# A change to a kernel

A Trainium2 kernel in Tile. Each change is traced through the code before it is run; then its result is given, and at the end why.

## The inputs

The reference program's inputs, by name, type and shape:

~~~text
L0_attn_hidden_states: float32 [32, 256, 128]
L0_attn_rel_pos: float32 [1]
L0_attn_Wq: float32 [128, 128]
L0_attn_Wk: float32 [128, 128]
L0_attn_Wv: float32 [128, 128]
L0_attn_Wo: float32 [128, 128]
L0_ffn_w_router: float32 [16, 128]
L0_ffn_gate_up_proj: float32 [16, 128, 512]
L0_ffn_down_proj: float32 [16, 256, 128]
L0_ffn_w_gate: float32 [256, 128]
L0_ffn_w_up: float32 [256, 128]
L0_ffn_w_down: float32 [128, 256]
L1_attn_Wq: float32 [128, 128]
L1_attn_bq: float32 [128]
L1_attn_Wk: float32 [128, 128]
L1_attn_bk: float32 [128]
L1_attn_Wv: float32 [128, 128]
L1_attn_bv: float32 [128]
L1_attn_Wo: float32 [128, 128]
L1_attn_bo: float32 [128]
L1_ffn_attention_mask: float32 [4, 1, 512, 512]
L1_ffn_position_ids: int32 [4, 512]
L1_ffn_router_w: float32 [128, 1]
L1_ffn_router_b: float32 [1]
L1_ffn_wq: float32 [128, 128]
L1_ffn_wk: float32 [128, 128]
L1_ffn_wv: float32 [128, 128]
L1_ffn_wo: float32 [128, 128]
L1_ffn_w1: float32 [128, 512]
L1_ffn_w2: float32 [512, 128]
L1_ffn_ln1: float32 [128]
L1_ffn_ln2: float32 [128]
~~~

## The kernel

This version passes the check below. Parts that the changes do not touch are left out, as marked.

~~~python
from contextlib import ExitStack, nullcontext
import numpy as np
import concourse.bass as bass
import concourse.tile as tile
from concourse import mybir
from concourse.bass import ds, ts
from concourse.masks import make_identity
from concourse._compat import with_exitstack
F32 = mybir.dt.float32
F32R = mybir.dt.float32r
I32 = mybir.dt.int32
U32 = mybir.dt.uint32
AF = mybir.ActivationFunctionType
ALU = mybir.AluOpType
AX = mybir.AxisListType
PSUM = bass.MemoryType.PSUM
DRAM = bass.MemoryType.DRAM
P = 128
B, L, DM = 32, 256, 128
NT = L // P
NTOK = B * L
NTT = NTOK // P
H0 = 8
H1 = 16
HD1 = DM // H1
E, FE = 16, 256
NSLOT = NTOK // P + E - 1
KTOP = 32
KC = KTOP - 1
NB_MASK = 4
GB = 4
NG = B // GB
F2 = 512
NFC = F2 // P
_COLS = [
# ... lines 36 to 39 left out
COL = {}
# ... lines 41 to 44 left out
NCOL = _at
# ... lines 46 to 72 left out
MAGIC = 12582912.0
INV2PI = float(1.0 / (2.0 * np.pi))
PI_A = 6.28125
PI_B = float(np.round((2.0 * np.pi - PI_A) * 2.0**20) / 2.0**20)
PI_C = float(2.0 * np.pi - PI_A - PI_B)
PI_MAX = 3.1415925
LOW = -3.0e38
class InOrder:
    def __init__(self, tc, engine):
        self.tc, self.engine, self.last = tc, engine, None
    def __getattr__(self, name):
        call = getattr(self.engine, name)
        def traced(*args, **kwargs):
            made = call(*args, **kwargs)
            ins = getattr(made, "ins", None)
            if ins is not None:
                if self.last is not None:
                    self.tc.add_manual_dep(ins, self.last.name, ORDER, reason="program order")
                self.last = ins
            return made
        return traced
class Engines:
    def __init__(self, tc, names):
        for name in ("tensor", "vector", "scalar", "gpsimd", "sync"):
            engine = getattr(tc.nc, name)
            setattr(self, name, InOrder(tc, engine) if name in names else engine)
ENG = ("tensor",)
ORDER = mybir.DependencyInfo(mybir.DependencyClass.NoSync, mybir.DependencyReason.SCHED_ONLY)
@with_exitstack
def seq_preln_kernel(ctx: ExitStack, tc: tile.TileContext, a: dict, out: bass.AP):
    nc = tc.nc
    const = ctx.enter_context(tc.tile_pool(name="const", bufs=1))
    keep = ctx.enter_context(tc.tile_pool(name="keep", bufs=1))
    dram = ctx.enter_context(tc.tile_pool(name="dram", bufs=1, space=DRAM))
    def loaded(name, src, shape, pool=const, eng=None):
        t = pool.tile(shape, F32, tag=name, name=name)
        (eng or nc.sync).dma_start(t, src)
        return t
    def fill(tag, shape, value):
        t = const.tile(shape, F32, tag=tag, name=tag)
        nc.gpsimd.memset(t, value)
        return t
    x = []
    for b in range(B):
        x.append(keep.tile([P, NT, DM], F32, tag=f"x{b}", name=f"x{b}"))
    def load_x(b):
        nc.sync.dma_start(x[b], a["x"][b].rearrange("(t p) d -> p t d", p=P))
    load_x(0)
    csts = [loaded("cst", a["cst"][:, :NCOL1], [P, NCOL1], eng=nc.scalar)]
    load_x(1)
    def col(name):
        at, n = COL[name]
        return csts[0][:, at : at + n] if at < NCOL1 else csts[1][:, at - NCOL1 : at - NCOL1 + n]
    ident = const.tile([P, P], F32, tag="ident", name="ident")
    make_identity(nc, ident)
    ones = fill("ones", [P, P], 1.0)
    neghalf = fill("neghalf", [P, 16], -0.5)
    def rsqrt(pool, src, eps, scale=None, dst=None):
        n = src.shape[1]
        ve = pool.tile([P, n], F32, tag=f"ve{n}", name="ve")
        if scale is None:
            nc.vector.tensor_scalar(ve, src, eps, None, ALU.add)
        else:
            nc.vector.tensor_scalar(ve, src, scale, eps, ALU.mult, ALU.add)
        rs = pool.tile([P, n], F32, tag=f"rs{n}", name="rs") if dst is None else dst
        nc.gpsimd.tensor_tensor(rs, ve, neghalf[:, :n], ALU.pow)
        return rs
    def normalised(dst, xb, mv, rs):
        for t in range(NT):
            nc.vector.tensor_scalar(
                dst[:, t, :], xb[:, t, :], mv[:, t, 0:1], rs[:, t : t + 1], ALU.subtract, ALU.mult
            )
    def layernorm(pool, xb, mv=None, rs=None):
        st = pool.tile([P, NT, 6], F32, tag="ln_st", name="ln_st")
        if mv is None:
            mv = pool.tile([P, NT, 2], F32, tag="ln_mv", name="ln_mv")
        for t in range(NT):
            nc.vector.bn_stats(st[:, t, :], xb[:, t, :])
            nc.vector.bn_aggr(mv[:, t, :], st[:, t, :])
        rs = rsqrt(pool, mv[:, :, 1], 1e-5, dst=rs)
        xh = pool.tile([P, NT, DM], F32, tag="ln_xh", name="ln_xh")
        normalised(xh, xb, mv, rs)
        return xh
    def transposed(pool, psum, src, tag):
        n = src.shape[1]
        pt = psum.tile([P, n, P], F32, tag="mm", name="pt")
        for t in range(n):
            nc.tensor.transpose(pt[:, t, :], src[:, t, :], ident)
        dst = pool.tile([P, n, P], F32, tag=tag, name=tag)
        nc.scalar.copy(dst, pt)
        return dst
    def flat(t):
        return t.rearrange("p a b -> p (a b)")
    x_d = dram.tile([NTOK, DM], F32, tag="x_d", name="x_d")
    y_d = dram.tile([NSLOT * P, DM], F32, tag="y_d", name="y_d")
    slot_i = keep.tile([P, NTT], I32, tag="slot_i", name="slot_i")
    with ExitStack() as layer0:
        wpool = layer0.enter_context(tc.tile_pool(name="w_l0", bufs=1))
        csts.append(loaded("cst0", a["cst"][:, NCOL1:], [P, NCOL - NCOL1], wpool, nc.scalar))
        wq0, wk0, wv0, wo0 = (loaded(n, a[n], [P, P], wpool, nc.scalar) for n in ("wq0", "wk0", "wv0", "wo0"))
        decay = wpool.tile([P, H0, 3 * P], F32, tag="decay", name="decay")
# ... lines 174 to 180 left out
        egu = wpool.tile([P, E, 2 * FE], F32, tag="egu", name="egu")
        edn = wpool.tile([P, E, 2, DM], F32, tag="edn", name="edn")
# ... lines 183 to 187 left out
        logits = wpool.tile([P, NTT, E], F32, tag="logits", name="logits")
        with ExitStack() as phase:
            pa = phase.enter_context(tc.tile_pool(name="pa", bufs=2))
            pa3 = phase.enter_context(tc.tile_pool(name="pa3", bufs=3))
            mm = phase.enter_context(tc.tile_pool(name="mm_a", bufs=3, space=PSUM))
            ps_s = phase.enter_context(tc.tile_pool(name="s_a", bufs=3, space=PSUM))
            ps_o = phase.enter_context(tc.tile_pool(name="o_a", bufs=2, space=PSUM))
            def retention(b):
                xh = layernorm(pa, x[b])
                xT = flat(transposed(pa, mm, xh, "xT"))
                pq = mm.tile([P, L], F32, tag="mm", name="pq")
                nc.tensor.matmul(pq, wq0, xT, start=True, stop=True)
                qT = pa.tile([P, L], F32, tag="qT", name="qT")
                nc.scalar.copy(qT, pq)
                qm = pa.tile([P, H0, L], F32, tag="qm", name="qm")
# ... lines 203 to 208 left out
                pk = mm.tile([P, L], F32, tag="mm", name="pk")
                nc.tensor.matmul(pk, wk0, xT, start=True, stop=True)
                kT = pa.tile([P, L], F32, tag="kT", name="kT")
                nc.scalar.copy(kT, pk)
                pv = mm.tile([P, NT, DM], F32, tag="mm", name="pv")
                for t in range(NT):
                    nc.tensor.matmul(pv[:, t, :], xT[:, ts(t, P)], wv0, start=True, stop=True)
                vm = pa.tile([P, NT, 2, DM], F32, tag="vm", name="vm")
# ... lines 217 to 223 left out
                po = ps_o.tile([P, L], F32, tag="o", name="po")
                for g in range(H0 // 2):
                    ws = []
                    for j in range(2):
                        h = 2 * g + j
                        s = ps_s.tile([P, 512], F32, tag="s", name="s")
                        nc.tensor.matmul(s[:, 0:L], kT[:, 0:P], qm[:, h, :], start=True, stop=True)
                        nc.tensor.matmul(s[:, L : L + P], kT[:, P:L], qm[:, h, P:L], start=True, stop=True)
                        w = pa3.tile([P, 3 * P], F32, tag="w", name="w")
# ... lines 233 to 238 left out
                oT = pa.tile([P, NT, P], F32, tag="oT", name="oT")
                nc.scalar.copy(flat(oT), po)
                py = mm.tile([P, NT, DM], F32, tag="mm", name="py")
# ... lines 242 to 244 left out
            def shared_expert(b):
# ... lines 246 to 248 left out
                pl = mm.tile([P, NT, E], F32, tag="mm", name="pl")
# ... lines 250 to 252 left out
                pg = mm.tile([P, 2, L], F32, tag="mm", name="pg")
                for c in range(2):
                    nc.tensor.matmul(pg[:, c, :], wg[:, ts(c, P)], flat(xT), start=True, stop=True)
                sg = pa.tile([P, 2, L], F32, tag="sg", name="sg")
                nc.scalar.activation(sg, pg, AF.Silu)
                pu = mm.tile([P, 2, L], F32, tag="mm", name="pu")
                for c in range(2):
                    nc.tensor.matmul(pu[:, c, :], wu[:, ts(c, P)], flat(xT), start=True, stop=True)
                h = pa.tile([P, 2, L], F32, tag="h", name="h")
                nc.vector.tensor_tensor(h, sg, pu, ALU.mult)
                py = mm.tile([P, NT, DM], F32, tag="mm", name="py2")
# ... lines 264 to 274 left out
        slot_tok = wpool.tile([P, NSLOT], I32, tag="slot_tok", name="slot_tok")
        slot_sc = wpool.tile([P, NSLOT], F32, tag="slot_sc", name="slot_sc")
        tile_e = wpool.tile([P, NSLOT], I32, tag="tile_e", name="tile_e")
        with ExitStack() as phase:
            pr = phase.enter_context(tc.tile_pool(name="pr", bufs=1))
            pr3 = phase.enter_context(tc.tile_pool(name="pr3", bufs=4))
            ps_r = phase.enter_context(tc.tile_pool(name="ps_r", bufs=1, space=PSUM))
            def big(tag):
                return pr.tile([P, NTT, E], F32, tag=tag, name=tag)
            def row(tag, n=NTT, dt=F32):
                return pr.tile([P, n], dt, tag=tag, name=tag)
            def over_e(t):
                return t.unsqueeze(2).to_broadcast([P, NTT, E])
            def over_t(t):
                return t.unsqueeze(1).to_broadcast([P, NTT, E])
# ... lines 290 to 300 left out
            p_in = ps_r.tile([P, NTT, E], F32, tag="p_in", name="p_in")
            p_all = ps_r.tile([P, NTT, E], F32, tag="p_all", name="p_all")
# ... lines 303 to 323 left out
            tiles = row("tiles", E)
# ... lines 325 to 347 left out
            past = pr.tile([P, NSLOT, E], F32, tag="past", name="past")
# ... lines 349 to 358 left out
            p_inv = ps_r.tile([P, 2, NSLOT], F32, tag="p_inv", name="p_inv")
            for t in range(NTT):
                rows = pr3.tile([P, P], F32, tag="rows", name="rows")
                nc.vector.tensor_scalar(rows, col("iota")[:, :P], rq[:, t : t + 1], None, ALU.is_equal)
                cols = pr3.tile([P, 2, NSLOT], F32, tag="cols", name="cols")
# ... lines 364 to 371 left out
        with ExitStack() as phase:
            pe = phase.enter_context(tc.tile_pool(name="pe", bufs=3))
            pe_in = phase.enter_context(tc.tile_pool(name="pe_in", bufs=8))
            mm = phase.enter_context(tc.tile_pool(name="mm_e", bufs=4, space=PSUM))
            ps_h = phase.enter_context(tc.tile_pool(name="h_e", bufs=2, space=PSUM))
            done = []
            for t in range(NSLOT):
                with tc.issue_after(done[t - 4]) if t >= 4 else nullcontext():
                    e = nc.tensor.value_load(tile_e[0:1, t : t + 1], min_val=0, max_val=E - 1)
                xg = pe_in.tile([P, DM], F32, tag="xg", name="xg")
# ... lines 382 to 385 left out
                xs = pe.tile([P, 1, DM], F32, tag="xs", name="xs")
                nc.vector.tensor_scalar(xs[:, 0, :], xg, slot_sc[:, t : t + 1], None, ALU.mult)
                xT = transposed(pe, mm, xs, "exT")
                ph = ps_h.tile([P, 2 * FE], F32, tag="ph", name="ph")
# ... lines 390 to 392 left out
                sg = pe.tile([P, FE], F32, tag="esg", name="esg")
                nc.scalar.activation(sg, ph[:, :FE], AF.Silu)
                h = pe.tile([P, 2, P], F32, tag="eh", name="eh")
                nc.vector.tensor_tensor(flat(h), sg, ph[:, FE:], ALU.mult)
                hT = transposed(pe, mm, h, "ehT")
                py = mm.tile([P, DM], F32, tag="mm", name="epy")
# ... lines 399 to 404 left out
                y = pe.tile([P, DM], F32, tag="ey", name="ey")
                nc.vector.tensor_copy(y, py)
                nc.sync.dma_start(y_d[ts(t, P), :], y)
    with ExitStack() as layer1:
        wpool = layer1.enter_context(tc.tile_pool(name="w_l1", bufs=1))
        wq1, wk1, wv1, wo1 = (loaded(n, a[n], [P, P], wpool) for n in ("wq1", "wk1", "wv1", "wo1"))
# ... lines 411 to 419 left out
        pos_i = wpool.tile([P, NB_MASK * NT], I32, tag="pos_i", name="pos_i")
        nc.sync.dma_start(pos_i, a["pos"])
        NP = NB_MASK * NT
        trig_d = dram.tile([NB_MASK * L, 12], F32, tag="trig_d", name="trig_d")
        with tc.tile_pool(name="pt", bufs=1) as pt:
            pos_f = pt.tile([P, NP], F32, tag="pos_f", name="pos_f")
            nc.vector.tensor_copy(pos_f, pos_i)
            ang, turns, red = (pt.tile([P, NP, 8], F32, tag=n, name=n) for n in ("ang", "turns", "red"))
            def per_pos(name):
                return col(name).unsqueeze(1).to_broadcast([P, NP, 8])
# ... lines 430 to 439 left out
            sc = pt.tile([P, NP, 8], F32, tag="sincos", name="sincos")
            nc.scalar.activation(sc, red, AF.Sin)
            trig = pt.tile([P, NP, 12], F32, tag="trig", name="trig")
            nc.vector.tensor_copy(trig[:, :, 0:4], sc[:, :, 4:8])
            nc.vector.tensor_scalar(trig[:, :, 4:8], sc[:, :, 0:4], -1.0, None, ALU.mult)
            nc.vector.tensor_copy(trig[:, :, 8:12], sc[:, :, 0:4])
            nc.sync.dma_start(trig_d.rearrange("(m p) c -> p m c", p=P), trig)
        pz = layer1.enter_context(tc.tile_pool(name="pz", bufs=1))
        pc = layer1.enter_context(tc.tile_pool(name="pc", bufs=2))
        pd = layer1.enter_context(tc.tile_pool(name="pd", bufs=1))
        ps_s = layer1.enter_context(tc.tile_pool(name="s_c", bufs=3, space=PSUM))
        mm = layer1.enter_context(tc.tile_pool(name="mm_c", bufs=1, space=PSUM))
        ps_o = layer1.enter_context(tc.tile_pool(name="o_c", bufs=1, space=PSUM))
        NKZ = 4
        kzs, vps, mzs, wsels = [], [], [], []
        for i in range(NKZ):
            kz = pz.tile([P, 4, 4, L], F32R, tag=f"kz{i}", name=f"kz{i}")
            nc.gpsimd.memset(kz.bitcast(F32), 0.0)
            nc.vector.tensor_copy(
                kz[96:P].rearrange("p j g t -> p (j g) t"),
                col("hot")[96:P].unsqueeze(2).to_broadcast([32, H1, L]),
            )
            kzs.append(kz)
        for i in range(2):
            vp = pz.tile([P, 32, 2, 32], F32, tag=f"vp{i}", name=f"vp{i}")
            nc.gpsimd.memset(vp, 0.0)
            for ab in range(2):
                nc.gpsimd.memset(vp[:, :, ab, 16 * ab + 8 : 16 * ab + 9], 1.0)
            vps.append(vp)
            mz = pz.tile([P, NT, P], F32R, tag=f"mz{i}", name=f"mz{i}")
            nc.gpsimd.memset(mz.bitcast(F32), 0.0)
            mzs.append(mz)
            w = pz.tile([P, H1, KTOP], F32, tag=f"wsel{i}", name=f"wsel{i}")
            nc.gpsimd.memset(w[:, :, KC:], 0.0)
            wsels.append(w)
        bo2 = pz.tile([P, DM], F32, tag="bo2", name="bo2")
        bvr = pz.tile([P, P], F32, tag="bvr", name="bvr")
        nc.vector.tensor_copy(bvr, bv1.to_broadcast([P, P]))
        pb = mm.tile([P, DM], F32, tag="mm", name="pb")
        nc.tensor.matmul(pb, bvr, wo1, start=True, stop=True)
        nc.vector.tensor_tensor(bo2, pb, bo1, ALU.add)
        mv2 = wpool.tile([P, NTT, 2], F32, tag="mv2", name="mv2")
        rs2 = wpool.tile([P, NTT], F32, tag="rs2", name="rs2")
        wcol = wpool.tile([P, NTT], F32, tag="wcol", name="wcol")
        up = wpool.tile([P, NTT], F32, tag="up", name="up")
        off = wpool.tile([P, NTT], F32, tag="off", name="off")
        st = [{} for _ in range(B // 2)]
        plan = []
        def put(slot, order, what, *args):
            plan.append((slot, order, len(plan), what, args))
        def gather(p):
            d = st[p]
            d["yg"] = pc.tile([P, 4, DM], F32, tag="yg", name="yg", bufs=1)
            for i in range(4):
                nc.gpsimd.indirect_dma_start(
                    out=d["yg"][:, i, :], out_offset=None, in_=y_d,
                    in_offset=bass.IndirectOffsetOnAxis(ap=slot_i[:, 4 * p + i : 4 * p + i + 1], axis=0),
                )
        def add_experts(p):
            for i in range(2):
                nc.gpsimd.tensor_tensor(x[2 * p + i], x[2 * p + i], st[p]["yg"][:, ts(i, 2), :], ALU.add)
        def stats(p):
            d = st[p]
            s6 = pc.tile([P, 4, 6], F32, tag="s6", name="s6", bufs=1)
            d["mv"] = pc.tile([P, 4, 2], F32, tag="mv", name="mv")
            for i in range(4):
                nc.vector.bn_stats(s6[:, i, :], x[2 * p + i // 2][:, i % 2, :])
                nc.vector.bn_aggr(d["mv"][:, i, :], s6[:, i, :])
            d["rs"] = rsqrt(pc, d["mv"][:, :, 1], 1e-5)
        def normal(p):
            d = st[p]
            d["xh"] = pc.tile([P, 4, DM], F32, tag="xh", name="xh", bufs=1)
            for i in range(4):
                nc.vector.tensor_scalar(
                    d["xh"][:, i, :], x[2 * p + i // 2][:, i % 2, :], d["mv"][:, i, 0:1], d["rs"][:, i : i + 1],
                    ALU.subtract, ALU.mult,
                )
            for b in (2 * p, 2 * p + 1):
                nc.gpsimd.tensor_tensor(x[b], x[b], bo2.unsqueeze(1).to_broadcast([P, NT, DM]), ALU.add)
        def turn(p):
            d = st[p]
            pt = mm.tile([P, 4, P], F32, tag="mm", name="pt")
            for i in range(4):
                nc.tensor.transpose(pt[:, i, :], d["xh"][:, i, :], ident)
            d["xT"] = pc.tile([P, 4 * P], F32, tag="xT", name="xT", bufs=1)
            nc.scalar.copy(d["xT"], flat(pt))
            d["qk"] = pc.tile([P, 2, 2 * L], F32, tag="qk", name="qk", bufs=1)
        def project(p, i):
            d = st[p]
            pq = mm.tile([P, 2 * L], F32, tag="mm", name="pq")
            nc.tensor.matmul(pq, (wq1, wk1)[i], d["xT"], start=True, stop=True)
            nc.scalar.activation(d["qk"][:, i, :], pq, AF.Identity, bias=(bq1, bk1)[i])
        def split(p):
            d = st[p]
            d["hi"] = pc.tile([P, 2, 2 * L], F32R, tag="hi", name="hi", bufs=1)
            d["lo"] = d["qk"].bitcast(F32R)
            nc.scalar.copy(d["hi"], d["qk"])
            nc.gpsimd.tensor_tensor(d["lo"], d["qk"], d["hi"].bitcast(F32), ALU.subtract)
        def move(b):
            d, bb = st[b // 2], b % 2
            qs = d["qs", bb] = pc.tile([P, 4, L], F32R, tag="qs", name="qs", bufs=NKZ)
            kz = d["kz", bb] = kzs[b % NKZ]
            hi, lo = (d[n].bitcast(F32)[:, :, ts(bb, L)] for n in ("hi", "lo"))
            for s, t in enumerate((hi, hi, lo)):
                nc.sync.dma_start(qs[ts(s, 32)].bitcast(F32), t[:, 0, :])
            for s, t in enumerate((hi, lo, hi)):
                for j in range(4):
                    nc.sync.dma_start(kz[ds(32 * s + HD1 * j, HD1), j].bitcast(F32), t[ts(j, 32), 1, :])
        def project_v(p):
            d = st[p]
            pv = mm.tile([P, 4, DM], F32, tag="mm", name="pv")
            for i in range(4):
                nc.tensor.matmul(pv[:, i, :], d["xT"][:, ts(i, P)], wv1, start=True, stop=True)
            vp = d["vp"] = vps[p % 2]
            for ab in range(2):
                nc.scalar.copy(
                    vp[:, :, ab, ds(16 * ab, HD1)],
                    pv.rearrange("p i (c a d) -> p (i c) a d", a=2, d=HD1)[:, :, ab, :],
                )
        def score_q(n):
            b, g, qt = n // 8, n % 8 // 2, n % 2
            d, bb = st[b // 2], b % 2
            if n % 8 == 0:
                d["mx", bb] = pc.tile([P, NT, H1], F32, tag="mx", name="mx")
            s = ps_s.tile([P, 4, L], F32, tag="s", name="s")
            for j in range(4):
                nc.tensor.matmul(
                    s[:, j, :], d["qs", bb][:96, g, ts(qt, P)], d["kz", bb][:96, j, g, :], start=True, stop=True
                )
            nc.vector.tensor_reduce(d["mx", bb][:, qt, ts(g, 4)], s, AX.X, ALU.max, negate=True)
        def maxima(b):
            mx, mz = st[b // 2]["mx", b % 2], mzs[b % 2]
            nc.vector.tensor_copy(mz[:, :, 96:112], mx)
            nc.vector.tensor_tensor(mz[:, :, 112:128], mx, mz[:, :, 96:112].bitcast(F32), ALU.subtract)
        def maxima_rows(b):
            d, bb, mz = st[b // 2], b % 2, mzs[b % 2]
            pt = mm.tile([P, NT, P], F32, tag="mm", name="pm")
            for t in range(NT):
                nc.tensor.transpose(pt[:, t, :], mz[:, t, :].bitcast(F32), ident)
            nc.scalar.copy(d["qs", bb][96:P], flat(pt)[96:P].unsqueeze(1).to_broadcast([32, 4, L]))
        def score_k(n):
            b, g, kt = n // 8, n % 8 // 2, n % 2
            d, bb = st[b // 2], b % 2
            s = ps_s.tile([P, 4, L], F32, tag="s", name="s")
            for j in range(4):
                nc.tensor.matmul(
                    s[:, j, :], d["kz", bb][:, j, g, ts(kt, P)], d["qs", bb][:, g, :], start=True, stop=True
                )
            d["pT", n] = pc.tile([P, 4, L], F32, tag="pT", name="pT", bufs=3)
            nc.scalar.activation(d["pT", n], s, AF.Exp, scale=HD1**-0.5)
        def values(n):
            b, g, kt = n // 8, n % 8 // 2, n % 2
            d, bb = st[b // 2], b % 2
            f, ab = g // 2, g % 2
            if n % 8 == 0:
                d["po", bb] = ps_o.tile([P, 2, L], F32, tag="o", name="po")
            pT = d.pop(("pT", n))
            for j in range(4):
                nc.tensor.matmul(
                    d["po", bb][ts(j, 32), f, :], d["vp"][:, (2 * bb + kt) * 8 + 4 * f + j, ab, :], pT[:, j, :],
                    start=ab == 0 and kt == 0, stop=ab == 1 and kt == 1,
                )
        def end_a(b):
            d, bb = st[b // 2], b % 2
            d["oS", bb] = pc.tile([P, 2, L], F32, tag="oS", name="oS", bufs=1)
            nc.scalar.copy(d["oS", bb], d["po", bb])
        def end_b(b):
            d, bb = st[b // 2], b % 2
            pt = mm.tile([P, NT, 2, P], F32, tag="mm", name="pt4")
            for t in range(NT):
                for f in range(2):
                    nc.tensor.transpose(pt[:, t, f, :], d["oS", bb][:, f, ts(t, P)], ident)
            heads = pt.rearrange("p t f (h w) -> p (t f h) w", w=16)
            rden = pc.tile([P, NT * H1], F32, tag="rden", name="rden", bufs=1)
            nc.vector.reciprocal(rden, heads[:, :, 8])
            d["oN", bb] = pc.tile([P, NT, DM], F32, tag="oN", name="oN", bufs=1)
            nc.vector.tensor_tensor(
                d["oN", bb].rearrange("p t (h d) -> p (t h) d", d=HD1), heads[:, :, :HD1],
                rden.unsqueeze(2).to_broadcast([P, NT * H1, HD1]), ALU.mult,
            )
        def end_c(b):
            d, bb = st[b // 2], b % 2
            d["oT", bb] = transposed(pc, mm, d["oN", bb], "oT")
        def end_d(b):
            d, bb = st[b // 2], b % 2
            py = mm.tile([P, NT, DM], F32, tag="mm", name="py")
            for t in range(NT):
                nc.tensor.matmul(py[:, t, :], d["oT", bb][:, t, :], wo1, start=True, stop=True)
            nc.vector.tensor_tensor(x[b], x[b], py, ALU.add)
        def weigh(b):
            s6 = pc.tile([P, NT, 6], F32, tag="s6b", name="s6", bufs=1)
# ... lines 631 to 634 left out
            for t in range(NT):
                at = b * NT + t
                junk = pc.tile([P, DM], F32, tag="junk", name="junk", bufs=1)
                nc.vector.scalar_tensor_tensor(
                    junk, x[b][:, t, :], mv2[:, at, 0:1], rw, ALU.subtract, ALU.mult,
                    accum_out=wcol[:, at : at + 1],
                )
        LAG = 11
        for p in range(B // 2):
# ... lines 644 to 648 left out
            put(at - 21, 6, turn, p)
            put(at - 20, 5, project, p, 0)
            put(at - 19, 5, project, p, 1)
            put(at - 18, 5, split, p)
            put(at - 13, 5, move, 2 * p)
            put(at - 5, 5, move, 2 * p + 1)
            put(at - 5, 5, project_v, p)
# ... lines 656 to 669 left out
        def unit(b0, nb, slot):
            d = {}
            tt = slice(b0 * NT, (b0 + nb) * NT)
            def deviations():
                rsqrt(pd, mv2[:, tt, 1], 1e-5, dst=rs2[:, tt])
            def weights():
                nc.vector.tensor_tensor(wcol[:, tt], wcol[:, tt], rs2[:, tt], ALU.mult)
                nc.vector.tensor_scalar(wcol[:, tt], wcol[:, tt], rb, None, ALU.add)
            def rows():
                pw = mm.tile([8, NT, P], F32, tag="mm", name="pw")
                by = wcol[:, tt].rearrange("p (b t) -> p b t", t=NT)
                for t in range(NT):
                    nc.tensor.transpose(pw[:nb, t, :], by[:, :, t], ident)
                d["w"] = pd.tile([8, L], F32, tag="wrow", name="wrow", bufs=2)
                nc.scalar.copy(d["w"][:nb], flat(pw)[:nb])
                d["v"] = pd.tile([8, KTOP], F32, tag="topv", name="topv")
                d["i"] = pd.tile([8, KTOP], U32, tag="topi", name="topi")
            def top8(r):
                at, w, v = ts(r, 8), d["w"][:nb], d["v"][:nb]
                nc.vector.max(v[:, at], w)
                nc.vector.max_index(d["i"][:nb, at], v[:, at], w)
                if r < KTOP // 8 - 1:
                    d["w"] = pd.tile([8, L], F32, tag="wrow", name="wrow", bufs=2)
                    nc.vector.match_replace(d["w"][:nb], v[:, at], w, LOW)
            def spread():
                thr_d = dram.tile([8, 1], F32, tag=f"thr_d{b0}", name="thr_d")
                nc.sync.dma_start(thr_d[:nb], d["v"][:nb, KC:])
                d["thr"] = pd.tile([P, 8], F32, tag="thr", name="thr", bufs=2)
                nc.sync.dma_start(d["thr"][:, :nb], thr_d.rearrange("b o -> o b")[:, :nb].to_broadcast([P, nb]))
                ti = pd.tile([8, KTOP], F32, tag="topf", name="topf")
                nc.vector.tensor_copy(ti[:nb], d["i"][:nb])
                eye = col("eye")[:nb, :nb].unsqueeze(2).to_broadcast([nb, nb, KTOP])
                d["z"] = pd.tile([8, 2, 8, KTOP], F32, tag="zz", name="zz")
                for i, src in enumerate((ti, d["v"])):
                    nc.vector.tensor_tensor(
                        d["z"][:nb, i, :nb], src[:nb].unsqueeze(1).to_broadcast([nb, nb, KTOP]), eye, ALU.mult
                    )
            def columns():
                pr = mm.tile([P, 8 * KTOP + 8], F32, tag="mm", name="pr")
                z = d["z"][:nb]
                nc.tensor.matmul(
                    pr[:, : nb * KTOP], ones[:nb], z[:, 0, :nb].rearrange("p b k -> p (b k)"), start=True, stop=True
                )
                ng = nb // GB
                for g in range(ng):
                    for i in range(2):
                        at = 8 * KTOP + 2 * i + g
                        nc.tensor.matmul(
                            pr[:, at : at + 1], z[:, i, ts(g, GB)].rearrange("p b k -> p (b k)"), ones[:nb, 0:1],
                            start=True, stop=True,
                        )
                d["sel"] = pd.tile([P, 8, NT, KTOP], F32, tag="sel", name="sel", bufs=2)
                for t in range(NT):
                    nc.vector.tensor_scalar(
                        d["sel"][:, :nb, t, :], pr[:, : nb * KTOP].rearrange("p (b k) -> p b k", k=KTOP),
                        col("token")[:, t : t + 1], None, ALU.is_equal,
                    )
                d["col"] = pd.tile([P, 2, 2], F32, tag="cols", name="cols", bufs=2)
                nc.vector.tensor_copy(
                    d["col"][:, :, :ng], pr[:, 8 * KTOP : 8 * KTOP + 4].rearrange("p (i g) -> p i g", g=2)[:, :, :ng]
                )
                d["idx"] = pd.tile([P, 2], I32, tag="idx", name="idx", bufs=2)
                g0 = b0 // GB
                nc.vector.tensor_tensor(
                    d["idx"][:, :ng], d["col"][:, 0, :ng], col("mrow")[:, g0 : g0 + ng], ALU.add
                )
                d["own"] = pd.tile([P, 2], F32, tag="own", name="own", bufs=2)
                nc.vector.tensor_scalar(
                    d["own"][:, :ng], d["col"][:, 0, :ng], col("valid")[:, 0:1], col("valid")[:, 1:2],
                    ALU.mult, ALU.add,
                )
            def rest():
                nc.vector.tensor_tensor(
                    up[:, tt].rearrange("p (b t) -> p b t", t=NT), wcol[:, tt].rearrange("p (b t) -> p b t", t=NT),
                    d["thr"][:, :nb].unsqueeze(2).to_broadcast([P, nb, NT]), ALU.is_le,
                )
                nc.vector.tensor_tensor(up[:, tt], up[:, tt], rs2[:, tt], ALU.mult)
                nc.vector.scalar_tensor_tensor(off[:, tt], mv2[:, tt, 0], -1.0, up[:, tt], ALU.mult, ALU.mult)
                nc.vector.tensor_scalar(up[:, tt], up[:, tt], 1.0, None, ALU.add)
# ... lines 749 to 755 left out
            put(slot + 14, 6, rest)
            for g in range(nb // GB):
                at = starts[-1] + 24 if starts else 0
                starts.append(max(at, slot + 14))
                group(b0 // GB + g, g, d, starts[-1])
        def group(g, gi, u, slot):
            d = {}
            bs = [GB * g + i for i in range(GB)]
            def mask_rows():
                d["m"] = pd.tile([P, L], F32, tag="mrows", name="mrows")
                d["t"] = pd.tile([P, 12], F32, tag="trows", name="trows")
                for dst, src in ((d["m"], a["mask"]), (d["t"], trig_d)):
                    nc.gpsimd.indirect_dma_start(
                        out=dst, out_offset=None, in_=src,
                        in_offset=bass.IndirectOffsetOnAxis(ap=u["idx"][:, gi : gi + 1], axis=0),
                    )
            def select():
                px = mm.tile([P, DM], F32, tag="mm", name="px")
                for t in range(NT):
                    for i, b in enumerate(bs):
                        nc.tensor.matmul(
                            px[ts(i, KTOP), :], u["sel"][:, GB * gi + i, t, :], x[b][:, t, :],
                            start=t == 0, stop=t == NT - 1,
                        )
                d["x"] = pd.tile([P, DM], F32, tag="xsel", name="xsel")
                nc.scalar.copy(d["x"], px)
            def sel_stats():
                s6 = pd.tile([P, 6], F32, tag="s6d", name="s6d")
                d["mv"] = pd.tile([P, 2], F32, tag="mvd", name="mvd")
                nc.vector.bn_stats(s6, d["x"])
                nc.vector.bn_aggr(d["mv"], s6)
                d["rs"] = rsqrt(pd, d["mv"][:, 1:2], 1e-5)
            def sel_normal():
                nc.vector.tensor_scalar(d["x"], d["x"], d["mv"][:, 0:1], d["rs"], ALU.subtract, ALU.mult)
                rms(d["x"])
            def rms(src):
                sq = pd.tile([P, DM], F32, tag="sq", name="sq")
                ss = pd.tile([P, 1], F32, tag="ss", name="ss")
                nc.vector.scalar_tensor_tensor(sq, src, 1.0, src, ALU.mult, ALU.mult, accum_out=ss)
                d["rr"] = rsqrt(pd, ss, 1e-6, 1.0 / DM)
            def gained(src, ln):
                d["hn"] = pd.tile([P, 1, DM], F32, tag="hn", name="hn")
                nc.vector.scalar_tensor_tensor(d["hn"][:, 0, :], src, d["rr"], ln, ALU.mult, ALU.mult)
            def hn_turn():
                d["hnT"] = transposed(pd, mm, d["hn"], "hnT")
            def mask_turn():
                nc.gpsimd.tensor_scalar(d["m"], d["m"], LOW, None, ALU.max)
                d["mT"] = transposed(pd, mm, d["m"].rearrange("p (t j) -> p t j", t=NT), "mT")
            def mask_cols():
                pm = mm.tile([P, KTOP], F32, tag="mm", name="pm")
                for t in range(NT):
                    for i in range(GB):
                        nc.tensor.matmul(
                            pm[ts(i, KTOP), :], d["mT"][:, t, ts(i, KTOP)], u["sel"][:, GB * gi + i, t, :],
                            start=t == 0, stop=t == NT - 1,
                        )
                d["ms"] = pd.tile([P, KTOP], F32, tag="msel", name="msel")
                nc.scalar.copy(d["ms"], pm)
            def qkv():
                pq = mm.tile([P, 3 * DM], F32, tag="mm", name="pqkv")
                nc.tensor.matmul(pq, d["hnT"][:, 0, :], wqkv2, start=True, stop=True)
                d["v"] = pd.tile([P, DM], F32, tag="vsel", name="vsel")
                nc.scalar.copy(d["v"], pq[:, 2 * DM :])
                d["r"] = pd.tile([P, 2, DM], F32, tag="rope", name="rope")
                d["side"] = pd.tile([P, 2 * H1, 2, 4], F32, tag="side", name="side")
# ... lines 821 to 832 left out
            def qk_turn():
                pt = mm.tile([P, 2, P], F32, tag="mm", name="pt2")
                for i in range(2):
                    nc.tensor.transpose(pt[:, i, :], d["r"][:, i, :], ident)
                d["kT"] = pd.tile([P, P], F32, tag="kTs", name="kTs")
                nc.scalar.copy(d["kT"], pt[:, 1, :])
                d["qm"] = pd.tile([P, 4, P], F32, tag="wide", name="qms", bufs=2)
                for j in range(4):
                    nc.scalar.activation(d["qm"][:, j, :], pt[:, 0, :], AF.Copy, scale=col("hm4")[:, j : j + 1])
            def sel_scores():
                d["s"] = pd.tile([P, H1, KTOP], F32, tag="wide", name="ssel", bufs=2)
                for half in range(2):
                    ps = ps_s.tile([P, 2, 4, P], F32, tag="s", name="ps")
# ... lines 846 to 858 left out
                top = d["top"] = pd.tile([P, H1], F32, tag="tops", name="tops")
# ... lines 860 to 863 left out
            def sel_exp():
                w = wsels[gi]
                nc.scalar.activation(w[:, :, :KC], d["s"][:, :, :KC], AF.Exp)
                d["wT"] = pd.tile([P, H1, KTOP], F32, tag="wide", name="wTs", bufs=2)
                nc.vector.transpose(flat(d["wT"]), flat(w))
                den = pd.tile([P, H1], F32, tag="dens", name="dens")
                nc.vector.tensor_reduce(den, w[:, :, :KC], AX.X, ALU.add)
                d["rden"] = pd.tile([P, H1], F32, tag="rdens", name="rdens")
                nc.vector.reciprocal(d["rden"], den)
            def sel_values():
                raw = pd.tile([P, DM], F32, tag="oraw", name="oraw")
                for half in range(2):
                    ps = ps_s.tile([P, 2, 512], F32, tag="s", name="pv")
# ... lines 877 to 886 left out
                d["o"] = pd.tile([P, 1, DM], F32, tag="osel", name="osel")
# ... lines 888 to 891 left out
            def o_turn():
                d["oT"] = transposed(pd, mm, d["o"], "oTs")
            def o_out():
                py = mm.tile([P, DM], F32, tag="mm", name="py")
                nc.tensor.matmul(py, d["oT"][:, 0, :], wo2, start=True, stop=True)
                d["x1"] = pd.tile([P, DM], F32, tag="x1s", name="x1s")
                nc.vector.tensor_tensor(d["x1"], d["x"], py, ALU.add)
                rms(d["x1"])
            def ffn_in():
                ph = mm.tile([P, NFC, P], F32, tag="mm", name="ph")
                for c in range(NFC):
                    nc.tensor.matmul(ph[:, c, :], w1[:, ts(c, P)], d["hnT"][:, 0, :], start=True, stop=True)
                d["h"] = pd.tile([P, NFC, P], F32, tag="wide", name="hs", bufs=2)
                nc.scalar.activation(d["h"], ph, AF.Gelu_apprx_tanh)
            def ffn_out():
                py = mm.tile([P, DM], F32, tag="mm", name="py")
                for c in range(NFC):
                    nc.tensor.matmul(py, d["h"][:, c, :], w2[:, c, :], start=c == 0, stop=c == NFC - 1)
                d["proc"] = pd.tile([P, DM], F32, tag="procs", name="procs")
                nc.vector.tensor_tensor(d["proc"], d["x1"], py, ALU.add)
                nc.vector.tensor_scalar(d["proc"], d["proc"], u["col"][:, 1, gi : gi + 1], None, ALU.mult)
                d["back"] = pd.tile([P, L], F32, tag="back", name="back")
                nc.vector.tensor_scalar(d["back"], col("iota"), u["own"][:, gi : gi + 1], None, ALU.is_equal)
            def passing(i):
                b = bs[i]
                z = d["z", i] = pd.tile([P, NT, DM], F32, tag="z", name="z", bufs=2)
                for t in range(NT):
                    at = b * NT + t
                    nc.gpsimd.tensor_scalar(
                        z[:, t, :], x[b][:, t, :], up[:, at : at + 1], off[:, at : at + 1], ALU.mult, ALU.add
                    )
            def finish(i):
                b = bs[i]
                pz2 = mm.tile([P, NT, DM], F32, tag="mm", name="pz2")
                for t in range(NT):
                    nc.tensor.matmul(
                        pz2[:, t, :], d["back"][ts(i, KTOP), ts(t, P)], d["proc"][ts(i, KTOP), :], start=True, stop=True
                    )
                nc.vector.tensor_tensor(d["z", i], d["z", i], pz2, ALU.add)
                nc.sync.dma_start(out[b].rearrange("(t p) d -> p t d", p=P), d["z", i])
            steps = [
                (0, mask_rows), (1, select), (2, sel_stats), (4, sel_normal), (5, mask_turn),
# ... lines 934 to 937 left out
            for at, f in steps:
                put(slot + at, 6, f)
            for i in range(GB):
                put(slot + 29 + i, 6, passing, i)
                put(slot + 30 + i, 6, finish, i)
        starts = []
        for b0, nb in ((0, 8), (8, 8), (16, 4), (20, 4), (24, 4), (28, 4)):
            unit(b0, nb, 8 * (b0 + nb - 1) + 7 + LAG + 6)
        plan.sort(key=lambda e: e[:3])
        nc = Engines(tc, ENG)
        for _, _, _, what, args in plan:
            what(*args)
def kernel(**inputs):
    import concourse.bacc as bacc
    from concourse.bass_utils import run_bass_kernel_spmd as run
    def g(name):
        return np.asarray(inputs[name])
    def t(name):
        return np.ascontiguousarray(g(name).T)
    small, decay = constants()
    chan = np.arange(DM).reshape(4, 4, HD1)
    jdg = chan.transpose(1, 2, 0).reshape(-1)
    fcad = chan.reshape(2, 2, 4, HD1).transpose(0, 2, 1, 3).reshape(-1)
    pos = g("L1_ffn_position_ids")[:, :L].reshape(NB_MASK * NT, P).T
    arrays = {
        "x": g("L0_attn_hidden_states"),
        "cst": small, "decay": decay,
        "wq0": g("L0_attn_Wq"), "wk0": g("L0_attn_Wk"), "wv0": g("L0_attn_Wv"), "wo0": g("L0_attn_Wo"),
        "wr": t("L0_ffn_w_router"), "wg": t("L0_ffn_w_gate"), "wu": t("L0_ffn_w_up"), "wd": t("L0_ffn_w_down"),
        "egu": g("L0_ffn_gate_up_proj"), "edn": g("L0_ffn_down_proj"),
        "wq1": t("L1_attn_Wq")[:, jdg], "wk1": t("L1_attn_Wk")[:, jdg],
        "wv1": t("L1_attn_Wv")[:, fcad], "wo1": t("L1_attn_Wo")[fcad],
        "bq1": g("L1_attn_bq")[jdg, None], "bk1": g("L1_attn_bk")[jdg, None],
        "bv1": g("L1_attn_bv")[fcad, None], "bo1": g("L1_attn_bo")[None],
        "mask": g("L1_ffn_attention_mask")[:, 0, :L, :L].reshape(NB_MASK * L, L), "pos": pos,
        "rw": g("L1_ffn_router_w").reshape(1, DM), "rb": g("L1_ffn_router_b").reshape(1, 1),
        "wqkv2": np.concatenate([g("L1_ffn_wq"), g("L1_ffn_wk"), g("L1_ffn_wv")], 1),
        "wo2": g("L1_ffn_wo"), "w1": g("L1_ffn_w1"), "w2": g("L1_ffn_w2"),
        "ln1": g("L1_ffn_ln1")[None], "ln2": g("L1_ffn_ln2")[None],
    }
    arrays = {f"in_{k}": np.ascontiguousarray(v) for k, v in arrays.items()}
    nc = bacc.Bacc("TRN2", target_bir_lowering=False, num_devices=1)
    aps = {
        k[3:]: nc.dram_tensor(k, v.shape, mybir.dt.from_np(v.dtype), kind="ExternalInput").ap()
        for k, v in arrays.items()
    }
    out = nc.dram_tensor("out", [B, L, DM], F32, kind="ExternalOutput").ap()
    with tile.TileContext(nc) as tc:
        seq_preln_kernel(tc, aps, out)
    return run(nc, [arrays], core_ids=[0]).results[0]["out"]
~~~

## The check

Each version is built for the chip and then run in the instruction-level simulator with its race detector on. The run must end, and the outputs must be finite and agree with the reference within bounds. A version can fail by a data race, a semaphore race, a deadlock, NaN or inf, wrong values, a read of memory that it has not written, or a refusal by the build. The simulator fills memory that was never written with NaN and refuses most reads of bytes that still belong to an earlier tile. Tile gives a tile its slot at its first write; tiles of one tag take their slots in the order in which the code first writes them, while other ready work may be reordered; a deadlock over slots is found when the kernel is built.

## Change 1, to the kernel above

~~~diff
--- before.py
+++ after.py
@@ -96,7 +96,6 @@
         for name in ("tensor", "vector", "scalar", "gpsimd", "sync"):
             engine = getattr(tc.nc, name)
             setattr(self, name, InOrder(tc, engine) if name in names else engine)
-ENG = ("tensor",)
 ORDER = mybir.DependencyInfo(mybir.DependencyClass.NoSync, mybir.DependencyReason.SCHED_ONLY)
 @with_exitstack
 def seq_preln_kernel(ctx: ExitStack, tc: tile.TileContext, a: dict, out: bass.AP):
@@ -153,12 +152,12 @@
         xh = pool.tile([P, NT, DM], F32, tag="ln_xh", name="ln_xh")
         normalised(xh, xb, mv, rs)
         return xh
-    def transposed(pool, psum, src, tag):
+    def transposed(pool, psum, src, tag, bufs=None):
         n = src.shape[1]
         pt = psum.tile([P, n, P], F32, tag="mm", name="pt")
         for t in range(n):
             nc.tensor.transpose(pt[:, t, :], src[:, t, :], ident)
-        dst = pool.tile([P, n, P], F32, tag=tag, name=tag)
+        dst = pool.tile([P, n, P], F32, tag=tag, name=tag, bufs=bufs)
         nc.scalar.copy(dst, pt)
         return dst
     def flat(t):
@@ -461,7 +460,7 @@
             )
             kzs.append(kz)
         for i in range(2):
-            vp = pz.tile([P, 32, 2, 32], F32, tag=f"vp{i}", name=f"vp{i}")
+            vp = pz.tile([P, 16, 2, 32], F32, tag=f"vp{i}", name=f"vp{i}")
             nc.gpsimd.memset(vp, 0.0)
             for ab in range(2):
                 nc.gpsimd.memset(vp[:, :, ab, 16 * ab + 8 : 16 * ab + 9], 1.0)
@@ -521,9 +520,9 @@
             pt = mm.tile([P, 4, P], F32, tag="mm", name="pt")
             for i in range(4):
                 nc.tensor.transpose(pt[:, i, :], d["xh"][:, i, :], ident)
-            d["xT"] = pc.tile([P, 4 * P], F32, tag="xT", name="xT", bufs=1)
+            d["xT"] = pc.tile([P, 4 * P], F32, tag="xT", name="xT", bufs=2)
             nc.scalar.copy(d["xT"], flat(pt))
-            d["qk"] = pc.tile([P, 2, 2 * L], F32, tag="qk", name="qk", bufs=1)
+            d["qk"] = pc.tile([P, 2, 2 * L], F32, tag="qk", name="qk", bufs=2)
         def project(p, i):
             d = st[p]
             pq = mm.tile([P, 2 * L], F32, tag="mm", name="pq")
@@ -531,7 +530,7 @@
             nc.scalar.activation(d["qk"][:, i, :], pq, AF.Identity, bias=(bq1, bk1)[i])
         def split(p):
             d = st[p]
-            d["hi"] = pc.tile([P, 2, 2 * L], F32R, tag="hi", name="hi", bufs=1)
+            d["hi"] = pc.tile([P, 2, 2 * L], F32R, tag="hi", name="hi", bufs=2)
             d["lo"] = d["qk"].bitcast(F32R)
             nc.scalar.copy(d["hi"], d["qk"])
             nc.gpsimd.tensor_tensor(d["lo"], d["qk"], d["hi"].bitcast(F32), ALU.subtract)
@@ -545,16 +544,16 @@
             for s, t in enumerate((hi, lo, hi)):
                 for j in range(4):
                     nc.sync.dma_start(kz[ds(32 * s + HD1 * j, HD1), j].bitcast(F32), t[ts(j, 32), 1, :])
-        def project_v(p):
-            d = st[p]
-            pv = mm.tile([P, 4, DM], F32, tag="mm", name="pv")
-            for i in range(4):
-                nc.tensor.matmul(pv[:, i, :], d["xT"][:, ts(i, P)], wv1, start=True, stop=True)
-            vp = d["vp"] = vps[p % 2]
+        def project_v(b):
+            d, bb = st[b // 2], b % 2
+            pv = mm.tile([P, NT, DM], F32, tag="mm", name="pv")
+            for t in range(NT):
+                nc.tensor.matmul(pv[:, t, :], d["xT"][:, ts(2 * bb + t, P)], wv1, start=True, stop=True)
+            vp = d["vp", bb] = vps[b % 2]
             for ab in range(2):
                 nc.scalar.copy(
                     vp[:, :, ab, ds(16 * ab, HD1)],
-                    pv.rearrange("p i (c a d) -> p (i c) a d", a=2, d=HD1)[:, :, ab, :],
+                    pv.rearrange("p t (c a d) -> p (t c) a d", a=2, d=HD1)[:, :, ab, :],
                 )
         def score_q(n):
             b, g, qt = n // 8, n % 8 // 2, n % 2
@@ -596,7 +595,7 @@
             pT = d.pop(("pT", n))
             for j in range(4):
                 nc.tensor.matmul(
-                    d["po", bb][ts(j, 32), f, :], d["vp"][:, (2 * bb + kt) * 8 + 4 * f + j, ab, :], pT[:, j, :],
+                    d["po", bb][ts(j, 32), f, :], d["vp", bb][:, 8 * kt + 4 * f + j, ab, :], pT[:, j, :],
                     start=ab == 0 and kt == 0, stop=ab == 1 and kt == 1,
                 )
         def end_a(b):
@@ -619,7 +618,7 @@
             )
         def end_c(b):
             d, bb = st[b // 2], b % 2
-            d["oT", bb] = transposed(pc, mm, d["oN", bb], "oT")
+            d["oT", bb] = transposed(pc, mm, d["oN", bb], "oT", 1)
         def end_d(b):
             d, bb = st[b // 2], b % 2
             py = mm.tile([P, NT, DM], F32, tag="mm", name="py")
@@ -652,7 +651,8 @@
             put(at - 18, 5, split, p)
             put(at - 13, 5, move, 2 * p)
             put(at - 5, 5, move, 2 * p + 1)
-            put(at - 5, 5, project_v, p)
+            put(at + 4, 5, project_v, 2 * p)
+            put(at + 12, 5, project_v, 2 * p + 1)
         for n in range(8 * B):
             put(n, 0, score_q, n)
             put(n + LAG, 1, score_k, n)
@@ -698,44 +698,38 @@
                 nc.sync.dma_start(d["thr"][:, :nb], thr_d.rearrange("b o -> o b")[:, :nb].to_broadcast([P, nb]))
                 ti = pd.tile([8, KTOP], F32, tag="topf", name="topf")
                 nc.vector.tensor_copy(ti[:nb], d["i"][:nb])
-                eye = col("eye")[:nb, :nb].unsqueeze(2).to_broadcast([nb, nb, KTOP])
-                d["z"] = pd.tile([8, 2, 8, KTOP], F32, tag="zz", name="zz")
-                for i, src in enumerate((ti, d["v"])):
-                    nc.vector.tensor_tensor(
-                        d["z"][:nb, i, :nb], src[:nb].unsqueeze(1).to_broadcast([nb, nb, KTOP]), eye, ALU.mult
-                    )
+                d["z"] = pd.tile([8, 8, KTOP], F32, tag="zz", name="zz")
+                nc.vector.tensor_tensor(
+                    d["z"][:nb, :nb], ti[:nb].unsqueeze(1).to_broadcast([nb, nb, KTOP]),
+                    col("eye")[:nb, :nb].unsqueeze(2).to_broadcast([nb, nb, KTOP]), ALU.mult,
+                )
             def columns():
                 pr = mm.tile([P, 8 * KTOP + 8], F32, tag="mm", name="pr")
-                z = d["z"][:nb]
+                z = d["z"][:nb, :nb]
                 nc.tensor.matmul(
-                    pr[:, : nb * KTOP], ones[:nb], z[:, 0, :nb].rearrange("p b k -> p (b k)"), start=True, stop=True
+                    pr[:, : nb * KTOP], ones[:nb], z.rearrange("p b k -> p (b k)"), start=True, stop=True
                 )
                 ng = nb // GB
                 for g in range(ng):
-                    for i in range(2):
-                        at = 8 * KTOP + 2 * i + g
-                        nc.tensor.matmul(
-                            pr[:, at : at + 1], z[:, i, ts(g, GB)].rearrange("p b k -> p (b k)"), ones[:nb, 0:1],
-                            start=True, stop=True,
-                        )
+                    at = 8 * KTOP + g
+                    nc.tensor.matmul(
+                        pr[:, at : at + 1], z[:, ts(g, GB)].rearrange("p b k -> p (b k)"), ones[:nb, 0:1],
+                        start=True, stop=True,
+                    )
                 d["sel"] = pd.tile([P, 8, NT, KTOP], F32, tag="sel", name="sel", bufs=2)
                 for t in range(NT):
                     nc.vector.tensor_scalar(
                         d["sel"][:, :nb, t, :], pr[:, : nb * KTOP].rearrange("p (b k) -> p b k", k=KTOP),
                         col("token")[:, t : t + 1], None, ALU.is_equal,
                     )
-                d["col"] = pd.tile([P, 2, 2], F32, tag="cols", name="cols", bufs=2)
-                nc.vector.tensor_copy(
-                    d["col"][:, :, :ng], pr[:, 8 * KTOP : 8 * KTOP + 4].rearrange("p (i g) -> p i g", g=2)[:, :, :ng]
-                )
+                d["col"] = pd.tile([P, 2], F32, tag="cols", name="cols", bufs=2)
+                nc.vector.tensor_copy(d["col"][:, :ng], pr[:, 8 * KTOP : 8 * KTOP + ng])
                 d["idx"] = pd.tile([P, 2], I32, tag="idx", name="idx", bufs=2)
                 g0 = b0 // GB
-                nc.vector.tensor_tensor(
-                    d["idx"][:, :ng], d["col"][:, 0, :ng], col("mrow")[:, g0 : g0 + ng], ALU.add
-                )
+                nc.vector.tensor_tensor(d["idx"][:, :ng], d["col"][:, :ng], col("mrow")[:, g0 : g0 + ng], ALU.add)
                 d["own"] = pd.tile([P, 2], F32, tag="own", name="own", bufs=2)
                 nc.vector.tensor_scalar(
-                    d["own"][:, :ng], d["col"][:, 0, :ng], col("valid")[:, 0:1], col("valid")[:, 1:2],
+                    d["own"][:, :ng], d["col"][:, :ng], col("valid")[:, 0:1], col("valid")[:, 1:2],
                     ALU.mult, ALU.add,
                 )
             def rest():
@@ -770,15 +764,23 @@
                         in_offset=bass.IndirectOffsetOnAxis(ap=u["idx"][:, gi : gi + 1], axis=0),
                     )
             def select():
-                px = mm.tile([P, DM], F32, tag="mm", name="px")
+                px = mm.tile([P, DM + 1], F32, tag="mm", name="px")
                 for t in range(NT):
                     for i, b in enumerate(bs):
                         nc.tensor.matmul(
-                            px[ts(i, KTOP), :], u["sel"][:, GB * gi + i, t, :], x[b][:, t, :],
+                            px[ts(i, KTOP), :DM], u["sel"][:, GB * gi + i, t, :], x[b][:, t, :],
+                            start=t == 0, stop=t == NT - 1,
+                        )
+                for t in range(NT):
+                    for i, b in enumerate(bs):
+                        nc.tensor.matmul(
+                            px[ts(i, KTOP), DM:], u["sel"][:, GB * gi + i, t, :], wcol[:, b * NT + t : b * NT + t + 1],
                             start=t == 0, stop=t == NT - 1,
                         )
                 d["x"] = pd.tile([P, DM], F32, tag="xsel", name="xsel")
-                nc.scalar.copy(d["x"], px)
+                nc.scalar.copy(d["x"], px[:, :DM])
+                d["w"] = pd.tile([P, 1], F32, tag="wsel", name="wsel", bufs=2)
+                nc.scalar.copy(d["w"], px[:, DM:])
             def sel_stats():
                 s6 = pd.tile([P, 6], F32, tag="s6d", name="s6d")
                 d["mv"] = pd.tile([P, 2], F32, tag="mvd", name="mvd")
@@ -909,7 +911,7 @@
                     nc.tensor.matmul(py, d["h"][:, c, :], w2[:, c, :], start=c == 0, stop=c == NFC - 1)
                 d["proc"] = pd.tile([P, DM], F32, tag="procs", name="procs")
                 nc.vector.tensor_tensor(d["proc"], d["x1"], py, ALU.add)
-                nc.vector.tensor_scalar(d["proc"], d["proc"], u["col"][:, 1, gi : gi + 1], None, ALU.mult)
+                nc.vector.tensor_scalar(d["proc"], d["proc"], d["w"], None, ALU.mult)
                 d["back"] = pd.tile([P, L], F32, tag="back", name="back")
                 nc.vector.tensor_scalar(d["back"], col("iota"), u["own"][:, gi : gi + 1], None, ALU.is_equal)
             def passing(i):
@@ -944,7 +946,7 @@
         for b0, nb in ((0, 8), (8, 8), (16, 4), (20, 4), (24, 4), (28, 4)):
             unit(b0, nb, 8 * (b0 + nb - 1) + 7 + LAG + 6)
         plan.sort(key=lambda e: e[:3])
-        nc = Engines(tc, ENG)
+        nc = Engines(tc, ("tensor", "vector", "scalar", "gpsimd", "sync"))
         for _, _, _, what, args in plan:
             what(*args)
 def kernel(**inputs):
~~~

### Trace

1. The hunks, in order.
- `ENG` is removed.
- `transposed` gains `bufs=None`, passed to `pool.tile`.
- `vp0`, `vp1` in `pz`: [P,32,2,32] becomes [P,16,2,32].
- Tags `xT`, `qk`, `hi` in `pc`: 1 slot becomes 2.
- `project_v` works per batch: `pv` [P,NT,DM] in tag `mm`, writing `vps[b % 2]`.
- `values` reads `d["vp", bb][:, 8*kt+4*f+j, ab, :]`.
- `end_c`: tag `oT` gets 1 slot.
- Plan: `project_v` moves from `at-5` to `at+4` and `at+12`.
- `spread`, `columns`: `zz` and `cols` lose the value half.
- `select`: `px` [P,129], a second matmul group on `wcol`, new tile `d["w"]`, tag `wsel`, 2 slots.
- `ffn_out` multiplies by `d["w"]`.
- `Engines` chains all five engines in program order.

2. Does `bufs=None` change the other callers? They pass nothing, so None is evidently meant as the pool's default. The Trainium skill does not say how None is treated. No fault follows from the printed lines.

3. Space per partition. `xT` +2048 B, `qk` +4096 B, `hi` +4096 B: +10240. `vp` falls from 8192 to 4096 B, twice: −8192. `oT` from 2 slots of 1024 B to 1: −1024. `zz` from 2048 to 1024 B: −1024. These cancel to 0. `wsel` adds two slots of 4 B of data, `cols` halves. The total cannot be formed, since the weight tiles of `w_l1` are left out. Growth is two small padded slots. In PSUM `px` is 516 B and `pv` 1024 B, each within the one bank of `mm`; 6+1+1 = 8 banks as before.

4. Indices of `project_v`. `xT` holds `xh[:, i]` with i = 2·bb + t, from `x[2*p + i//2][:, i%2]`. For b=0: columns 0:128, 128:256. For b=31: p=15, bb=1, blocks 2 and 3, columns 256:512. `"p t (c a d) -> p (t c) a d"` with a=2, d=8 gives c=8 and (t c)=16, matching `vp[:, :, ab, ds(16*ab, 8)]`, [P,16,8]. In `values` the index is 8·kt+4·f+j: n=0, j=0 gives 0; kt=1, f=1, j=3 gives 15. In range, and equal to the old index less 16·bb. The ones at columns 8 and 24 come from the memsets and the copies touch only 0:8 and 16:24.

5. Is `vp` written before its readers and after the previous batch's? The line that sets `at` and the `put` of `values` are left out. The printed lines bound them: `move(2p)` at `at-13` and `move(2p+1)` at `at-5` are 8 apart, one batch of `score_q` slots, and `move(b)` must precede `score_q(8b)`, so `at-13` ≤ 16p. `values(n)` pops `pT` made by `score_k` at n+11, so it stands at n+11 or later. With at=16p: `project_v(0)` at 4, `values(0)` from 11; `project_v(1)` at 12, `values(8)` from 19; `project_v(2)` at 20 rewrites `vp0`, whose last reader `values(7)` stands at 18+δ. `pT` has 3 slots, which holds δ to at most 2 or so. At δ=2 both fall on slot 20, where order 5 follows the low order numbers of the attention steps (`score_q` 0, `score_k` 1). The unit slot `8*(b0+nb-1)+7+LAG+6` leaves 6 slots after the last `score_k` for `values`, four end steps and `weigh`, which points to a small δ. The offset +4 fits at=16p: the write lands just after the last read of batch b−2. The margin is thin and the exact value is unseen.

6. Do the two slots of `xT` suffice? `turn(p)` writes at `at-21`; the last reader is now `project_v(2p+1)` at `at+12`. With 16 slots per pair, `turn(p+1)` is at `at-5` (second slot) and `turn(p+2)` at `at+11`, order 6. That is one plan slot before `project_v(2p+1)` at `at+12`. This comparison needs only the step of 16 per pair, which follows from 8 `score_q` per batch over 32 batches and 16 pairs.

7. Lifetimes by hand, relative to pair 0's `at`=A. xT(0): written A−21, read until A+12. xT(1): written A−5, read until A+28. xT(2): written A+11. At A+11 both slots are live, so `nc.scalar.copy(d["xT"], flat(pt))` of `turn(2)` needs xT(0) released, that is the two matmuls of `project_v(1)` done. The lifetime of 33 slots exceeds 2×16 = 32 by one. In the passing code the last read was `at-5` order 5 and the next write `turn(p+1)` at `at-5` order 6: read first, then write, with one slot. That agrees with the step of 16.

8. Can the scheduler run `project_v(1)` ahead? Its matmuls write `pv`, tag `mm`, pool `mm_c` with `bufs=1`. In the sorted plan `pt` of `turn(2)` (A+11) is first written before `pv` of `project_v(1)` (A+12), and tiles of one tag are first written in code order. The tensor chain in `InOrder` also puts the four transposes before these matmuls. So `pt` holds the only `mm` bank until its reader, the scalar copy into xT(2), is done. The cycle: the copy needs an `xT` slot; xT(0) is freed only after the matmuls of `project_v(1)`; those need the `mm` bank; the bank is freed only after the copy. The other slot, xT(1), is freed by `project_v(3)` at A+28, later still and under the same bank. No schedule breaks this. It first closes at p=0 and repeats up to p=13 (`turn(15)`).

9. `qk` and `hi`: written `at-20` to `at-18`, last read by `move(2p+1)` at `at-5`; the next pair writes from `at-4`. Two slots are more than needed.

10. `oT` with 1 slot: `end_c(b)` writes, `end_d(b)` reads, and the next batch comes 8 slots on. The puts are left out, but the 6-slot bound of step 5 places `end_d(b)` before `end_c(b+1)`.

11. `columns`: for nb=4, `z` is [4,4,32]; `(b k)` merges stride 32 with 32 elements, contiguous. `pr` columns 256..256+ng are written and exactly those are copied. `idx` and `own` read `[:, :ng]`.

12. `select`, the two groups in one bank. The Trainium skill, PSUM — Partial Sum Buffer, states that a starting matmul clears the written-bits of the bank on its quadrants, not the data, and that matmuls complete in program order. The x group (t=0, t=1) is finished on every quadrant before the `wcol` group starts, so columns 0:128 keep their sums. Column 128 is overwritten at t=0 and added at t=1. `wcol[:, tt]` is written by `weigh` and `weights` before `rows`, and the one-hot `sel` picks the same value that `d["v"]` held. Both readers are scalar copies. Tag `wsel` in `pd` is distinct from `wsel0`, `wsel1` in `pz`. Groups start at least 24 slots apart, so two slots cover `select` to `ffn_out`.

13. The five chains add scheduling edges only, in plan order. They would turn any other write-before-release in the plan into a cycle; here they also fix the scalar copy of `turn(2)` ahead of the copies in `project_v(1)`, which tightens step 8.

14. Weighing. The slot cycle of step 8 is certain on every schedule and is met while the kernel is built, before any value is computed. The `vp` margin of step 5 and the small SBUF growth of step 3 are only possible faults. The forecast is a deadlock over the `xT` and `mm` slots.

Verdict before the run: it deadlocks (chance of passing: 4 in 100).

### Result

The version deadlocked.

~~~text
DeadlockException: Deadlock detected!
Tile xT_8312 (needed by I-8313, InstTensorCopy from kernel.py::86) is waiting for a slot of tag 'xT' (without tag= or offset=, a tile's tag is its name) of pool 'pc' (bufs=2); all of that tag's slots are held by xT_8050, xT_8135.
Tile pv_8333 (needed by I-8334, InstMatmult from kernel.py::86) is waiting for a slot of tag 'mm' of pool 'mm_c' (bufs=1); all of that tag's slots are held by pt_8307.
If the tiles on a line above must be live at the same time, raise bufs= for their tag or give some of them another tag.
  line 987, in kernel: with tile.TileContext(nc) as tc:
~~~

## Trying a fix

Step 8 found it: `xT_8312` is the third `xT` of `turn(2)`, `xT_8050` and `xT_8135` hold both slots, and `pv_8333` of `project_v(1)` waits for the `mm` slot of `pt_8307`. A repair must place `turn(p + 2)` after `project_v(2p + 1)`.

~~~diff
--- before.py
+++ after.py
@@ -646,5 +646,5 @@
             put(at - 27, 5, stats, p)
             put(at - 24, 5, normal, p)
-            put(at - 21, 6, turn, p)
+            put(at - 20, 5, turn, p)
             put(at - 20, 5, project, p, 0)
             put(at - 19, 5, project, p, 1)
~~~

`turn(p + 2)` and `project_v(2p + 1)` now share slot and order; the third sort key puts the older pair's entry first, and `turn` still precedes its own `project`. So the matmuls that release the `xT` slot come before `pt` takes the bank. No space is added, and `move` at `at - 13` stays behind `split`. Unseen remain the `vp` margin of step 5, which the deadlock may have hidden, and the five chains. A pass is likely. Chance of passing: 80 in 100.

The patched version passed the check.

The run confirms that moving `turn` from `at - 21`, order 6, to `at - 20`, order 5, cures the cycle with all of change 1 kept; no other deadlock showed, but the patched version was not run on a chip. It gives up one plan slot of lead for `turn`. "A repair must place" is too strong: a third `xT` slot would also break the cycle, its space untested. "the third `xT` of `turn(2)`" and "now share slot and order" rest on the left-out line that sets `at`.

## Why change 1 failed

The rule comes from the check's statement: a tile gets its slot at its first write, and tiles of one tag are first written in code order. A slot is free again only after its tile's last access, here its last reader.

In the original kernel `project_v` stood at `at - 5`, order 5. The next pair's `turn` fell on the same slot at order 6, so the reader came first and one `xT` slot sufficed.

On a chip. The build stops while the instructions are being ordered, so no program exists and nothing reaches a chip.

The trace in hindsight. Steps 6 to 8 decided it, and they hold. The spacing of 16 rests on a left-out line; the message and the passing run agree with it. That the cycle first closes at p=0 remains an inference, since the message names no pair.

Step 5 guessed `at`=16p and the place of `values`; step 10 rested on left-out `put` lines. Step 13 is too strong where it says that the chains would turn any other write-before-release into a cycle: each chain orders one engine only, so such a write closes a cycle only if the late reader stands behind it on that engine or depends on something that waits for it. The run names no second fault. The patched version keeps `bufs=None`, the smaller `vp`, one `oT` slot, the second group in `px` and all five chains, so those doubts close for the build and the simulator, though no run tested them one by one.

To carry over. When a change to a slot plan moves the last reader of a tile later, compare the span from first write to last read with `bufs` times the spacing between writes. If it exceeds that, or equals it with the new write ahead of the last read in the plan, check whether the late reader waits for the blocked write, either by engine order or for a slot that is held until that write is done, such as a PSUM bank that it reads.
